# A change to a kernel

A Trainium2 kernel in raw Bass for eight cores. Each change is traced through the code before it is run; then its result is given, and at the end why.

## The inputs

The reference program's inputs, by name, type and shape, before any split over the cores:

~~~text
L0_attn_x: float32 [4, 1024, 256]
L0_attn_Wq: float32 [256, 256]
L0_attn_bq: float32 [256]
L0_attn_Wk: float32 [256, 256]
L0_attn_bk: float32 [256]
L0_attn_Wv: float32 [256, 256]
L0_attn_bv: float32 [256]
L0_attn_W1: float32 [256, 256]
L0_attn_b1: float32 [256]
L0_attn_W2: float32 [1024, 256]
L0_attn_b2: float32 [1024]
L0_attn_W3: float32 [256, 1024]
L0_attn_b3: float32 [256]
L0_ffn_Wq: float32 [256, 256]
L0_ffn_Wk: float32 [256, 256]
L0_ffn_Wv: float32 [256, 256]
L0_ffn_Wo: float32 [256, 256]
L0_ffn_g1: float32 [256]
L0_ffn_b1: float32 [256]
L0_ffn_g2: float32 [256]
L0_ffn_b2: float32 [256]
L0_ffn_Wg: float32 [256, 8]
L0_ffn_W1: float32 [8, 256, 128]
L0_ffn_W2: float32 [8, 128, 256]
~~~

## The kernel

This version passes the check below. Parts that the changes do not touch are left out, as marked.

~~~python
import math
from contextlib import ExitStack
import concourse.bass as bass
from concourse import mybir
ACT = mybir.ActivationFunctionType
ALU = mybir.AluOpType
AX = mybir.AxisListType
F32 = mybir.dt.float32
F32R = mybir.dt.float32r
BF16 = mybir.dt.bfloat16
U32 = mybir.dt.uint32
CORES = 8
P = 128
NB, S, D = 4, 1024, 256
HID = 1024
NH, DK = 16, 16
NE, EH = 8, 128
T = S // P
K = D // P
HALF = 512
C = S // HALF
TH = T // C
M2 = HID // P
LN_EPS = 1e-5
NORM_FLOOR = 1e-24
PARTS = 2
NPOS = 3
STACK = NPOS * DK
SHIFT_ROWS = 2
ROWS = 64
RING = 10
SLOTS = 4
VW = 32
QUARTER = HALF // 4
class LayerNorm:
    def __init__(self, sb, nc, name, mhalf, groups, once=None, twice=0):
        tiles, self.groups, self.mhalf = groups[-1].stop, groups, mhalf
        self.columns = [[0] * (g < (len(groups) if once is None else once)) + [1] * (g < twice)
                        for g in range(len(groups))]
        self.stats = sb(f"{name}_stats", [P, tiles, 6])
        self.mean_var = sb(f"{name}_mean_var", [P, tiles, 2])
        self.spread = sb(f"{name}_spread", [P, tiles, 2 if twice else 1])
        self.rstd = sb(f"{name}_rstd", [P, tiles, 2 if twice else 1])
        self.stats_done = nc.alloc_semaphore(f"{name}_stats_done")
        self.moments_done = nc.alloc_semaphore(f"{name}_moments_done")
        self.spread_done = nc.alloc_semaphore(f"{name}_spread_done")
        self.rstd_ready = nc.alloc_semaphore(f"{name}_rstd_ready")
    def tile_stats(self, dve, t, src):
        dve.bn_stats(self.stats[:, t, :], src).then_inc(self.stats_done, 1)
    def moments(self, dve, g):
        some = self.groups[g]
        dve.wait_ge(self.stats_done, some.stop)
        for t in some:
            dve.bn_aggr(self.mean_var[:, t, :], self.stats[:, t, :]).then_inc(self.moments_done, 1)
        dve.wait_ge(self.moments_done, some.stop)
        tiles = slice(some.start, some.stop)
        for u in self.columns[g]:
            scale, add = ((1.0, LN_EPS), (1.0 + LN_EPS, LN_EPS * LN_EPS))[u]
            dve.tensor_scalar(self.spread[:, tiles, u], self.mean_var[:, tiles, 1], scale, add, ALU.mult, ALU.add)\
                .then_inc(self.spread_done, 1)
    def roots(self, pool, g):
        some, columns = self.groups[g], self.columns[g]
        tiles, factors = slice(some.start, some.stop), slice(columns[0], columns[-1] + 1)
        pool.wait_ge(self.spread_done, sum(len(c) for c in self.columns[:g + 1]))
        pool.tensor_tensor(self.rstd[:, tiles, factors], self.spread[:, tiles, factors],
                           self.mhalf[:, 0:len(some) * len(columns)].rearrange("p (t u) -> p t u", u=len(columns)),
                           ALU.pow).then_inc(self.rstd_ready, 1)
    def wait_roots(self, eng, g):
        eng.wait_ge(self.rstd_ready, g + 1)
    def normalise(self, dve, t, dst, src, factor=0):
        return dve.tensor_scalar(dst, src, self.mean_var[:, t, 0:1], self.rstd[:, t, factor:factor + 1],
                                 ALU.subtract, ALU.mult)
def three_products(pe, out, w, m, first, last):
    pe.matmul(out, w[0], m[0], start=first, stop=False)
    pe.matmul(out, w[0], m[1], start=False, stop=False)
    return pe.matmul(out, w[1], m[0], start=False, stop=last)
def build(nc, a, out):
    with ExitStack() as ctx:
        def sb(name, shape, dt=F32):
            return ctx.enter_context(nc.sbuf_tensor(name, shape, dt))
        size = {F32: 4, F32R: 4, BF16: 2}
        def region(*layers):
            held, buffers = [], []
            for layer in layers:
                held.append(sum(math.prod(shape[1:]) * size[dt] for _, shape, dt in layer))
            for layer in layers[:-1]:
                with ExitStack() as layer_ctx:
                    buffers += [layer_ctx.enter_context(nc.sbuf_tensor(*buffer)) for buffer in layer]
            buffers += [sb(*buffer) for buffer in layers[-1]]
            if held[-1] < max(held):
                sb(f"{layers[-1][0][0]}_room", [P, (max(held) - held[-1]) // 4])
            return buffers
        def weight_pair(name, shape):
            hi = sb(f"{name}_hi", shape, F32R)
            lo, raw = region([(f"{name}_lo", shape, F32R)], [(f"{name}_raw", shape, F32)])
            return (hi, lo), raw
        def flat(buffer):
            return buffer[:, :, :].rearrange("p a b -> p (a b)")
        def semaphore(name):
            return nc.alloc_semaphore(name)
# ... lines 101 to 158 left out
        banks = ctx.enter_context(nc.psum_tensor("banks", [P, 8, HALF], F32))
        X, Y = 0, 4
# ... lines 161 to 177 left out
        loaded = {n: semaphore(f"{n}_loaded") for n in weights if n != "WqkT"}
        wqk_loaded = [semaphore(f"wqk_loaded{k}") for k in range(K)]
        turn = {n: i for i, n in enumerate(loaded)}
        first_hi_cut, first_cut = semaphore("wqk_hi_cut"), semaphore("wqk_cut")
        hi_cut, later_cut = (semaphore(f"weights_{n}") for n in ("hi_cut", "later_cut"))
        def load_weights(eng, n):
            eng.dma_start(weights[n][2][:, :, :], a[n].rearrange("(k p) n -> p k n", p=P))\
                .then_inc(loaded[n], 16)
        def cut_weights_hi(act, n):
            hi, lo, raw = weights[n]
            act.wait_ge(loaded[n], 16)
            act.activation(hi[:, :, :], raw[:, :, :], ACT.Copy).then_inc(hi_cut, 1)
        def cut_weights_lo(eng, n):
            hi, lo, raw = weights[n]
            eng.wait_ge(hi_cut, turn[n] + 1)
            eng.tensor_tensor(lo[:, :, :], raw[:, :, :], hi[:, :, :].bitcast(F32), ALU.subtract)\
                .then_inc(later_cut, 1)
        def wait_weights(pe, n):
            pe.wait_ge(later_cut, turn[n] + 1)
        ident_zeroed, ident_ready = semaphore("ident_zeroed"), semaphore("ident_ready")
        consts, ones_set = semaphore("consts_loaded"), semaphore("v_ones_set")
        rows_loaded, rows_spread, rows_copied = (semaphore(f"bias_rows_{n}") for n in ("loaded", "spread", "copied"))
# ... lines 200 to 207 left out
        x_loaded = [semaphore(f"x_loaded{g}") for g in range(PAIRS)]
        x_normed = semaphore("x_normed")
        xT_ready, xT_hi, xT_lo = (semaphore(f"xT_{n}") for n in ("ready", "hi", "lo"))
        qk_ready, qk_biased = semaphore("qk_ready"), semaphore("qk_biased")
        squared, floored, rnorm_ready = semaphore("squared"), semaphore("floored"), semaphore("rnorm_ready")
        q_scaled = semaphore("q_scaled")
        v_ready, v_hi, v_lo = semaphore("v_ready"), semaphore("v_hi"), semaphore("v_lo")
        fold_ready, fold_hi, fold_lo = semaphore("fold_ready"), semaphore("fold_hi"), semaphore("fold_lo")
        w1_rows_loaded, moved = semaphore("w1_rows_loaded"), semaphore("b1_moved_steps")
        qkT_ready, qkT_hi, qkT_lo = (semaphore(f"qkT_{n}") for n in ("ready", "hi", "lo"))
        tile_ready, f32_done = semaphore("tile_ready"), semaphore("f32_done")
        hi_done, lo_done = semaphore("hi_done"), semaphore("lo_done")
        o_ready, den_inverted, o_done = semaphore("o_ready"), semaphore("den_inverted"), semaphore("o_done")
        h3_ready, h3_biased, h3_normed = semaphore("h3_ready"), semaphore("h3_biased"), semaphore("h3_normed")
        x1_done = semaphore("x1_done")
        prepared, rows_zeroed = semaphore("buffers_prepared"), semaphore("last_rows_zeroed")
        wo_last_loaded, last_ready = semaphore("wo_last_loaded"), semaphore("last_heads_ready")
        wo_added, last_added = semaphore("wo_added"), semaphore("last_heads_added")
        last_scaled, last_part_added = semaphore("last_head_scaled"), semaphore("last_head_part_added")
        a_normed, z_done = semaphore("a_normed"), semaphore("z_done")
        unit_hi, rest_done, again_done = semaphore("unit_hi"), semaphore("rest_done"), semaphore("unit_again")
        unit_ready = semaphore("unit_ready")
        av_ready, av_copied, vh_ready = semaphore("av_ready"), semaphore("av_copied"), semaphore("vh_ready")
        q_loaded = [semaphore(f"q_loaded{n}") for n in range(SLOTS)]
        k_loaded = [semaphore(f"k_loaded{n}") for n in range(SLOTS)]
        shift_loaded = [semaphore(f"shift_loaded{n}") for n in range(SLOTS)]
        max_ready, max_read = semaphore("max_ready"), semaphore("max_read")
        shift_hi_done, shift_cut = semaphore("shift_hi_done"), semaphore("shift_cut")
        negated_done = semaphore("negated_done")
        st_ready, exp_done, pv_done = semaphore("st_ready"), semaphore("exp_done"), semaphore("pv_done")
        o_copied = semaphore("o_copied")
        inv_done = semaphore("inv_done")
        aoT_ready = semaphore("aoT_ready")
        aoT_hi, aoT_lo = semaphore("aoT_hi"), semaphore("aoT_lo")
        wo_ready, m_normed = semaphore("wo_ready"), semaphore("m_normed")
        xfT_ready, xf_done, xf_hi, xf_lo = (semaphore(f"xf_{n}") for n in ("ready", "done", "hi", "lo"))
        gate_ready, choose, gap_exp_done = semaphore("gate_ready"), semaphore("choose"), semaphore("gap_exp_done")
        up_ready, up_hi, up_lo = semaphore("up_ready"), semaphore("up_hi"), semaphore("up_lo")
        down_ready, y_summed, y_normed = semaphore("down_ready"), semaphore("y_summed"), semaphore("y_normed")
        part_scaled, part_added = semaphore("part_scaled"), semaphore("part_added")
        out_done, out_stored = semaphore("out_done"), semaphore("out_stored")
        CUT_P = [0, T]
        CUT_H1 = [2 * T, 2 * T + K + M2]
        CUT_H2 = [2 * T + K, 2 * T + 2 * K + M2]
        CUT_A = 2 * (T + K + M2)
        def bank_of(n):
            if n < 2 * T:
                return X + n % 4
            for c in range(C):
                if CUT_H1[c] <= n < CUT_H1[c] + K:
                    return Y + n - CUT_H1[c]
            return Y + (n - CUT_H2[0]) % 4 if n < CUT_H1[1] else X + (n - CUT_H2[1]) % 4
        AX_BANK = (X, Y + 2)
        UNITS = ((1, 0, 0, 2), (1, 1, 0, 3), (0, 0, 0, 0), (0, 1, 0, 1), (1, 0, 1, 2), (1, 1, 1, 3))
        EARLY_UNITS = 4
        AV_BANK = (4, 5, 0, 1)
        AGAIN_AT = (1, 2)
        def unit_block(n, at):
            which, m, c, _ = UNITS[n]
            return key_blocks[c][:, NPOS * m + at, :] if which else query_blocks[m][:, at, :]
        ST, ST_BANKS, PV = 4, 3, 7
        DIRECT = 2
        WO_BANK, LAST_BANK = 2, ((1, 6, 2, 0), (5, 3, 1, 6))
        GATE_BANK, UP_BANK, DOWN_BANK, FINAL_BANK = 6, (7, 0, 1), (2, 4), (7, 0, 1, 4)
        def last_out(n, t):
            return banks[:, LAST_BANK[n][t], 0:D]
# ... lines 274 to 286 left out
        TURNS = list(max_bank_turns())
        STEP = {turn: n + 1 for n, turn in enumerate(TURNS)}
        READ = {turn: n + 1 for n, turn in enumerate(t for t in TURNS if t[0] != "maxima")}
        LATE_BANK = {STEP["head", NH - 3]: 3, STEP["head", NH - 2]: 0, STEP["head", NH - 1]: 4}
        def max_bank(step):
            return LATE_BANK.get(step, 2 * ((step - 1) % 2))
        def wait_turn(eng, step):
            turn = TURNS[step - 1]
            if turn[0] == "maxima":
                eng.wait_ge(negated_done, turn[1] + 1)
            else:
                eng.wait_ge(max_read, READ[turn])
        def key_tile(s):
            return s // 2 + TH * (s % 2)
        def group_rows(g, many):
            return slice(ROWS * g, ROWS * g + many)
# ... lines 303 to 307 left out
            def load_keys(j, c):
                m, row, to = j // (NH // K), DK * (j % (NH // K)), ROWS * c
                sp.dma_start(k_stack[to:to + STACK, j % SLOTS, :].bitcast(F32),
                             key_blocks[c][row:row + DK, NPOS * m:NPOS * m + NPOS, :].bitcast(F32))\
                    .then_inc(k_loaded[j % SLOTS], 16)
            def load_queries(j):
                m, row = j // (NH // K), DK * (j % (NH // K))
                for g in range(2):
                    sp.dma_start(q_stack[ROWS * g:ROWS * g + STACK, j % SLOTS, :].bitcast(F32),
                                 query_blocks[m][row:row + DK, :, :].bitcast(F32)).then_inc(q_loaded[j % SLOTS], 16)
            def load_shift(j):
                sp.wait_ge(negated_done, j + 1)
                for g in range(2):
                    row = ROWS * g + STACK
                    sp.dma_start(q_stack[row:row + SHIFT_ROWS, j % SLOTS, :].bitcast(F32), negated[:, j % 2, :].bitcast(F32))\
                        .then_inc(shift_loaded[j % SLOTS], 16)
            def load_rows(g):
                two = slice(pairs[g].start, pairs[g].stop)
                sp.dma_start(x_in[:, two, :], xb[:, two, :]).then_inc(x_loaded[g], 16)
# ... lines 327 to 346 left out
            def wait_unit(n):
                sp.wait_ge(rest_done, n + 1)
                sp.wait_ge(again_done, n + 1)
# ... lines 350 to 382 left out
        def _(pool):
            pool.memset(mhalf[:, :], -0.5).then_inc(ident_zeroed, 1)
            pool.memset(ident[:, :], 0.0).then_inc(ident_zeroed, 1)
            pool.wait_ge(ident_zeroed, 2)
            pool.affine_select(out=ident[:, :], in_=ident[:, :], compare_op=ALU.not_equal, fill=1.0, base=0,
                               pattern=[[-1, P]], channel_multiplier=1).then_inc(ident_ready, 1)
            pool.memset(ones_line[:, :], 1.0).then_inc(ident_ready, 1)
# ... lines 390 to 422 left out
            def cut_shift(j):
                parts = shift_parts[:, j % 2, :].rearrange("p (n t) -> p n t", n=SHIFT_ROWS)
                pool.wait_ge(max_read, READ["tile", j, TH - 1])
                if j >= 2:
                    pool.wait_ge(max_ready, STEP["maxima", j - 2])
                pool.tensor_copy(parts[:, 0, :], maxima[:, j % 2, :]).then_inc(shift_hi_done, 1)
                pool.wait_ge(shift_hi_done, j + 1)
                pool.tensor_tensor(parts[:, 1, :], maxima[:, j % 2, :], parts[:, 0, :].bitcast(F32), ALU.subtract)\
                    .then_inc(shift_cut, 1)
            def head_values(j):
                if j >= 2:
                    pool.wait_ge(pv_done, 4 * (j - 1))
                pool.tensor_copy(vh[:, j % 2, :, 0:DK], rows_v[:, :, DK * j:DK * j + DK]).then_inc(vh_ready, 1)
# ... lines 436 to 458 left out
        def _(act):
            def cut_hi(n, hi):
                act.wait_ge(f32_done, n + 1)
                act.activation(hi, f32[:, n % 2, :], ACT.Copy).then_inc(hi_done, 1)
            def make(n, bank, func, **kw):
                if n < CUT_A:
                    act.wait_ge(tile_ready, n + 1)
                if n >= 2:
                    act.wait_ge(lo_done, n - 1)
                act.activation(f32[:, n % 2, :], banks[:, bank, :], func, **kw).then_inc(f32_done, 1)
            def x_transposed_hi(c):
                for k in range(K):
                    act.wait_ge(xT_ready, K * c + k + 1)
                    act.activation(xT[0][:, k, HALF * c:HALF * c + HALF], banks[:, X + K * c + k, :], ACT.Copy)\
                        .then_inc(xT_hi, 1)
            def values_hi(n):
                act.wait_ge(v_ready, n + 1)
                act.activation(v[0][:, 2 * n:2 * n + 2, 0:D], banks[:, X + n, :].rearrange("p (u d) -> p u d", u=2),
                               ACT.Copy).then_inc(v_hi, 1)
            def qk_transposed_hi(tiles):
                for n in tiles:
                    which, c, k = 1 - n // (C * K), n // K % 2, n % K
                    act.wait_ge(qkT_ready, n + 1)
                    act.activation((qT, kT)[which][0][:, k, HALF * c:HALF * c + HALF], banks[:, Y + n % 4, :],
                                   ACT.Copy).then_inc(qkT_hi, 1)
            def scale_q(c):
                act.wait_ge(rnorm_ready, c + 1)
                for t in halves[c]:
                    act.activation(qk[:, t, 0:D], qk[:, t, 0:D], ACT.Copy, scale=rnorm[:, t, 0:1])\
                        .then_inc(q_scaled, 1)
            def probabilities(c, tiles):
                for kt in tiles:
                    n = CUT_P[c] + kt
                    make(n, bank_of(n), ACT.Exp, scale=rnorm[:, kt, 1:2])
                    cut_hi(n, wide[0][:, kt, :])
            def hidden_1(c):
                for m in range(K):
                    n = CUT_H1[c] + m
                    make(n, bank_of(n), ACT.Relu, bias=b1_moved[:, 1, m:m + 1])
                    cut_hi(n, h1T[0][:, m, :])
            def hidden_2(c):
                for m in range(M2):
                    n = CUT_H2[c] + m
                    make(n, bank_of(n), ACT.Relu, bias=b2_col[:, m:m + 1])
                    cut_hi(n, wide[0][:, m, :])
# ... lines 504 to 546 left out
            def attention_input(c):
                for k in range(K):
                    n = CUT_A + K * c + k
                    act.wait_ge(tile_ready, n + 1)
                    make(n, AX_BANK[c] + k, ACT.Identity, bias=col["b1"][:, k:k + 1], scale=col["g1"][:, k:k + 1])
                    cut_hi(n, axT[0][:, k, HALF * c:HALF * c + HALF])
            def unit_first(n):
                which, m, c, bank = UNITS[n]
                act.wait_ge(unit_ready, n + 1)
                act.activation(unit_block(n, 0), banks[:, bank, :], ACT.Copy,
                               scale=1.0 if which else DK ** -0.5).then_inc(unit_hi, 1)
            def values_copied(n):
                act.wait_ge(av_ready, n + 1)
                act.activation(rows_v[:, 2 * n:2 * n + 2, :],
                               banks[:, AV_BANK[n], :].rearrange("p (u d) -> p u d", u=2), ACT.Copy)\
                    .then_inc(av_copied, 1)
# ... lines 563 to 573 left out
            def exponential(j, s):
                n = T * j + s
                act.wait_ge(st_ready, n + 1)
                if n >= RING:
                    act.wait_ge(pv_done, (n - RING) // 2 + 1)
                act.activation(probs[:, n % RING, :], banks[:, ST + n % ST_BANKS, :], ACT.Exp).then_inc(exp_done, 1)
            def copy_shift(j):
                step = STEP["maxima", j]
                act.wait_ge(max_ready, step)
                if j >= 2:
                    act.wait_ge(shift_loaded[(j - 2) % SLOTS], 16 * 2 * ((j - 2) // SLOTS + 1))
                act.activation(negated[:, j % 2, :], banks[0:SHIFT_ROWS * TH, max_bank(step), 0:P], ACT.Copy,
                               scale=-1.0)\
                    .then_inc(negated_done, 1)
            def copy_o(j):
                act.wait_ge(pv_done, 4 * (j + 1))
                if j >= 2:
                    act.wait_ge(max_ready, STEP["head", j - 2])
                act.activation(o_out[:, j % 2, :], banks[:, PV, 0:QUARTER], ACT.Copy).then_inc(o_copied, 1)
            def attention_hi(k):
                act.wait_ge(aoT_ready, k + 1)
                act.activation(aoT[0][:, k, :], banks[:, k, :], ACT.Copy).then_inc(aoT_hi, 1)
# ... lines 596 to 618 left out
            def expert_hi(e):
                act.wait_ge(up_ready, e + 1)
                act.activation(hidden[0][:, e, :], banks[:, UP_BANK[e % 3], :], ACT.Relu).then_inc(up_hi, 1)
            def expert_scaled(e):
                act.wait_ge(down_ready, 2 * (e + 1))
                if e >= 2:
                    act.wait_ge(part_added, e - 1)
                for u in range(2):
                    act.activation(moe_part[:, e % 2, u, :], banks[:, DOWN_BANK[e % 2] + 1, D * u:D * u + D], ACT.Copy,
                                   scale=cw[:, 2 + u, e:e + 1]).then_inc(part_scaled, 1)
# ... lines 629 to 639 left out
            def cut_lo(n, hi, lo):
                dve.wait_ge(hi_done, n + 1)
                dve.tensor_tensor(lo, f32[:, n % 2, :], hi.bitcast(F32), ALU.subtract).then_inc(lo_done, 1)
            def cut_many(first, tiles, dst):
                for m in tiles:
                    cut_lo(first + m, dst[0][:, m, :], dst[1][:, m, :])
            def attention_rows(c):
                for t in halves[c]:
                    bank = banks[:, (Y, X)[c] + t % 4, :]
                    dve.wait_ge(o_ready, t + 1)
                    dve.reciprocal(rden[:, t:t + 1], bank[:, D:D + 1]).then_inc(den_inverted, 1)
                    dve.wait_ge(den_inverted, t + 1)
                    dve.tensor_scalar(tok[:, t, :], bank[:, 0:D], rden[:, t:t + 1], None, ALU.mult)\
                        .then_inc(o_done, 1)
            def values_lo(n):
                two = slice(2 * n, 2 * n + 2)
                dve.wait_ge(v_hi, n + 1)
                dve.tensor_tensor(v[1][:, two, 0:D], banks[:, X + n, :].rearrange("p (u d) -> p u d", u=2), v[0][:, two, 0:D].bitcast(F32),
                                  ALU.subtract).then_inc(v_lo, 1)
            def floor_norms(c):
                half = slice(TH * c, TH * c + TH)
                dve.wait_ge(squared, 2 * TH * (c + 1))
                dve.tensor_scalar(ssq_floor[:, half, :], ssq[:, half, :], NORM_FLOOR, None, ALU.max)\
                    .then_inc(floored, 1)
            def qk_transposed_lo(n):
                which, c, k = 1 - n // (C * K), n // K % 2, n % K
                half = slice(HALF * c, HALF * c + HALF)
                dst = (qT, kT)[which]
                dve.wait_ge(qkT_hi, n + 1)
                dve.tensor_tensor(dst[1][:, k, half], banks[:, Y + n % 4, :], dst[0][:, k, half].bitcast(F32),
                                  ALU.subtract).then_inc(qkT_lo, 1)
            def mlp_rows(c, tiles):
                for t in tiles:
                    dve.wait_ge(h3_ready, t + 1)
                    dve.tensor_tensor(tok[:, t, :], banks[:, (X, Y)[c] + t % 4, 0:D], b3_row[:, :], ALU.add)\
                        .then_inc(h3_biased, 1)
                    dve.wait_ge(h3_biased, t + 1)
                    ln_out.tile_stats(dve, t, tok[:, t, :])
            def first_residual(g):
                ln_out.wait_roots(dve, g)
                for t in pairs[g]:
                    ln_out.normalise(dve, t, tok[:, t, :], tok[:, t, :]).then_inc(h3_normed, 1)
                for t in pairs[g]:
                    dve.wait_ge(h3_normed, t + 1)
                    dve.tensor_tensor(tok[:, t, :], tok[:, t, :], x_in[:, t, :], ALU.add).then_inc(x1_done, 1)
                for t in pairs[g]:
                    dve.wait_ge(x1_done, t + 1)
                    ln_z.tile_stats(dve, t, tok[:, t, :])
                ln_z.moments(dve, g)
            def attention_input(g):
                ln_z.wait_roots(dve, g)
                for t in pairs[g]:
                    ln_z.normalise(dve, t, a_rows[:, t, :], tok[:, t, :], 1).then_inc(a_normed, 1)
            def attention_input_lo(c):
                for k in range(K):
                    half = slice(HALF * c, HALF * c + HALF)
                    cut_lo(CUT_A + K * c + k, axT[0][:, k, half], axT[1][:, k, half])
            def unit_rest(n):
                which, m, c, bank = UNITS[n]
                dve.wait_ge(unit_hi, n + 1)
                dve.scalar_tensor_tensor(out=unit_block(n, 2 - which), in0=banks[:, bank, :],
                                         scalar=1.0 if which else DK ** -0.5, in1=unit_block(n, 0).bitcast(F32),
                                         op0=ALU.mult, op1=ALU.subtract).then_inc(rest_done, 1)
            def input_moments(g):
                dve.wait_ge(x_loaded[g], 16)
                for t in pairs[g]:
                    ln_in.tile_stats(dve, t, x_in[:, t, :])
                ln_in.moments(dve, g)
            def input_rows(g):
                ln_in.wait_roots(dve, g)
                for t in pairs[g]:
                    ln_in.normalise(dve, t, xn[:, t, :], x_in[:, t, :]).then_inc(x_normed, 1)
            def x_transposed_lo(c):
                half = slice(HALF * c, HALF * c + HALF)
                for k in range(K):
                    dve.wait_ge(xT_hi, K * c + k + 1)
                    dve.tensor_tensor(xT[1][:, k, half], banks[:, X + K * c + k, :], xT[0][:, k, half].bitcast(F32),
                                      ALU.subtract).then_inc(xT_lo, 1)
# ... lines 718 to 796 left out
            def tile_maximum(j, q):
                step = STEP["tile", j, q]
                dve.wait_ge(max_ready, step)
                if q == 0 and j >= 2:
                    dve.wait_ge(shift_cut, j - 1)
                dve.tensor_reduce(maxima[:, j % 2, q:q + 1], banks[:, max_bank(step):max_bank(step) + 2, :],
                                  AX.XY, ALU.max).then_inc(max_read, 1)
            def divide_head(j):
                step = STEP["head", j]
                turned = banks[:, max_bank(step), 0:P].rearrange("p (u r) -> p u r", u=TH)
                dve.wait_ge(max_ready, step)
                if j >= NH - DIRECT:
                    dve.reciprocal(inv_sum[:, j % 2, :], turned[:, :, DK]).then_inc(max_read, 1)
                    return
                dve.reciprocal(inv_sum[:, j % 2, :], turned[:, :, DK]).then_inc(inv_done, 1)
                dve.wait_ge(inv_done, j + 1)
                dve.tensor_tensor(o_rows[:, :, DK * j:DK * j + DK], turned[:, :, 0:DK],
                                  inv_sum[:, j % 2, :].unsqueeze(2).to_broadcast([P, TH, DK]), ALU.mult)\
                    .then_inc(max_read, 1)
            def attention_lo(k):
                dve.wait_ge(aoT_hi, k + 1)
                dve.tensor_tensor(aoT[1][:, k, :], banks[:, k, :], aoT[0][:, k, :].bitcast(F32), ALU.subtract)\
                    .then_inc(aoT_lo, 1)
            def add_wo(k, two):
                rows = z[:, 2 * two:2 * two + 2, :]
                dve.wait_ge(wo_ready, 2 * k + two + 1)
                if k > 0:
                    dve.wait_ge(wo_added, two + 1)
                dve.tensor_tensor(rows, banks[:, WO_BANK + two, :].rearrange("p (t d) -> p t d", t=2), rows, ALU.add)\
                    .then_inc(wo_added, 1)
# ... lines 827 to 845 left out
            def last_head_row(n, t):
                dve.wait_ge(max_read, READ["head", NH - DIRECT + n])
                dve.wait_ge(last_ready, TH * n + t + 1)
                dve.wait_ge(*((wo_added, K + t // 2 + 1), (last_added, t + 1))[n])
                dve.scalar_tensor_tensor(out=z[:, t, :], in0=last_out(n, t),
                                         scalar=inv_sum[:, n, t:t + 1], in1=z[:, t, :], op0=ALU.mult, op1=ALU.add)\
                    .then_inc(last_added, 1)
# ... lines 853 to 873 left out
            def after(step):
                dve.wait_ge(choose, step)
            def step(instruction):
                instruction.then_inc(choose, 1)
            def expert_lo(e):
                dve.wait_ge(up_hi, e + 1)
                dve.scalar_tensor_tensor(out=hidden[1][:, e, :], in0=banks[:, UP_BANK[e % 3], :], scalar=0.0,
                                         in1=hidden[0][:, e, :].bitcast(F32), op0=ALU.max, op1=ALU.subtract)\
                    .then_inc(up_lo, 1)
# ... lines 883 to 897 left out
            step(dve.reciprocal(share[:, :, 0], gap_sum[:, :]))
            after(13)
            step(dve.tensor_tensor(share[:, :, 1], gap_exp[:, :], share[:, :, 0], ALU.mult))
            for u in range(2):
                step(dve.tensor_tensor(picked[:, u, :, :], lane[:, :, :],
                                       top_lane[:, :, u:u + 1].to_broadcast([P, TH, NE]), ALU.is_equal))
            after(16)
            for u in range(2):
                step(dve.tensor_tensor(weighted[:, u, :, :], picked[:, u, :, :],
                                       share[:, :, u:u + 1].to_broadcast([P, TH, NE]), ALU.mult))
            after(18)
            step(dve.tensor_tensor(cw[:, :, :], weighted[:, 0, :, :], weighted[:, 1, :, :], ALU.add))
            after(19)
            def expert_row(e, t, bank, column, ready):
                dve.wait_ge(down_ready, ready)
                if e > 0:
                    dve.wait_ge(y_summed, 2 * (e - 1) + min(t, 1) + 1)
                if t >= 2:
                    dve.wait_ge(part_added, e)
                dve.scalar_tensor_tensor(out=y_rows[:, t, :], in0=banks[:, bank, column:column + D],
                                         scalar=cw[:, t, e:e + 1], in1=(y_rows if e else z)[:, t, :],
                                         op0=ALU.mult, op1=ALU.add).then_inc(y_summed, 1)
            expert_lo(1)
            expert_lo(2)
            for e in range(NE - 1):
                for t in range(2):
                    expert_row(e, t, DOWN_BANK[e % 2], D * t, 2 * e + 1)
                if e + 3 < NE:
                    expert_lo(e + 3)
            def output_moments(t):
                expert_row(NE - 1, t, FINAL_BANK[t], 0, 2 * (NE - 1) + t + 1)
                dve.wait_ge(y_summed, 2 * (NE - 1) + t + 1)
                ln_o.tile_stats(dve, t, y_rows[:, t, :])
                ln_o.moments(dve, t)
            def output_rows(t):
                ln_o.wait_roots(dve, t)
                ln_o.normalise(dve, t, y_rows[:, t, :], y_rows[:, t, :]).then_inc(y_normed, 1)
                dve.wait_ge(y_normed, t + 1)
                dve.tensor_tensor(y_rows[:, t, :], y_rows[:, t, :], tok[:, t, :], ALU.add).then_inc(out_done, 1)
            for t in range(TH):
                output_moments(t)
                if t > 0:
                    output_rows(t - 1)
            output_rows(TH - 1)
        @block.tensor
        def _(pe):
            def values(n):
                for u in range(2):
                    t = 2 * n + u
                    pe.wait_ge(fold_lo, 1)
                    for k in range(K):
                        mm = three_products(pe, banks[:, X + n, D * u:D * u + D],
                                            [w[:, k, P * t:P * t + P] for w in xT], [m[:, k, :] for m in wv],
                                            k == 0, k == K - 1)
                mm.then_inc(v_ready, 1)
            def transpose_qk(tiles):
                for n in tiles:
                    which, c, k = 1 - n // (C * K), n // K % 2, n % K
                    if n == 0:
                        pe.wait_ge(qk_biased, T)
                    if which == 0:
                        pe.wait_ge(q_scaled, TH * (c + 1))
                    if n >= 4:
                        pe.wait_ge(qkT_lo, n - 3)
                    for q in range(TH):
                        mm = pe.transpose(banks[:, Y + n % 4, P * q:P * q + P],
                                          qk[:, TH * c + q, D * which + P * k:D * which + P * k + P], ident[:, :])
                    mm.then_inc(qkT_ready, 1)
            def fold_values():
                wait_weights(pe, "Wv")
                wait_weights(pe, "W1T")
                for m in range(K):
                    for k in range(K):
                        mm = three_products(pe, banks[:, X, D * m:D * m + D], [w[:, k, P * m:P * m + P] for w in wv],
                                            [o[:, k, :] for o in w1], k == 0, k == K - 1)
                mm.then_inc(fold_ready, 1)
            def scores(c, tiles):
                for kt in tiles:
                    n = CUT_P[c] + kt
                    if n >= 4:
                        pe.wait_ge(f32_done, n - 3)
                    if n < 4:
                        pe.wait_ge(v_lo, n + 1)
                    if kt == 0:
                        pe.wait_ge(qkT_lo, C * K + K * (c + 1))
                    for k in range(K):
                        mm = three_products(pe, banks[:, bank_of(n), :], [w[:, k, P * kt:P * kt + P] for w in kT],
                                            [m[:, k, HALF * c:HALF * c + HALF] for m in qT], k == 0, k == K - 1)
                    mm.then_inc(tile_ready, 1)
            def attend(c):
                for t in halves[c]:
                    bank, q = banks[:, (Y, X)[c] + t % 4, 0:D + 2], t % TH
                    if t == 0:
                        pe.wait_ge(ones_set, 2)
                        pe.wait_ge(v_lo, T // 2)
                        pe.wait_ge(qkT_lo, 4 * K)
                    if t == TH:
                        pe.wait_ge(f32_done, 2 * T)
                    for kt in range(T):
                        if q == 0:
                            pe.wait_ge(lo_done, CUT_P[c] + kt + 1)
                        mm = three_products(pe, bank, [w[:, kt, P * q:P * q + P] for w in wide],
                                            [m[:, kt, :] for m in v], kt == 0, kt == T - 1)
                    mm.then_inc(o_ready, 1)
            def transpose_o(c):
                pe.wait_ge(o_done, TH * (c + 1))
                for k in range(K):
                    if c == 1:
                        pe.wait_ge(f32_done, CUT_H2[0] + 4 + k + 1)
                    for q in range(TH):
                        mm = pe.transpose(banks[:, Y + k, P * q:P * q + P], tok[:, TH * c + q, P * k:P * k + P],
                                          ident[:, :])
                    mm.then_inc(tile_ready, 1)
            def hidden_2(c):
                wait_weights(pe, "W2T")
                for m in range(M2):
                    n = CUT_H2[c] + m
                    if m == 0 and c == 0:
                        pe.wait_ge(f32_done, CUT_H1[0] + K)
                    if m < 4 and c == 1:
                        pe.wait_ge(h3_biased, m + 1)
                    if m >= 4:
                        pe.wait_ge(f32_done, n - 3)
                    for k in range(K):
                        pe.wait_ge(lo_done, CUT_H1[c] + k + 1)
                        mm = three_products(pe, banks[:, bank_of(n), :], [w[:, k, P * m:P * m + P] for w in w2],
                                            [h[:, k, :] for h in h1T], k == 0, k == K - 1)
                    mm.then_inc(tile_ready, 1)
            def mlp_out(c, tiles):
                wait_weights(pe, "W3T")
                for t in tiles:
                    bank, q = banks[:, (X, Y)[c] + t % 4, 0:D], t % TH
                    if t == 0:
                        pe.wait_ge(o_done, T)
                    if t == TH:
                        pe.wait_ge(f32_done, CUT_H1[1] + K)
                    for m in range(M2):
                        if q == 0:
                            pe.wait_ge(lo_done, CUT_H2[c] + m + 1)
                        mm = three_products(pe, bank, [h[:, m, P * q:P * q + P] for h in wide],
                                            [w[:, m, :] for w in w3], m == 0, m == M2 - 1)
                    mm.then_inc(h3_ready, 1)
            WARM = (14, 2, 3, 8)
            pe.wait_ge(ident_ready, 1)
            def transpose_x(c, many):
                for q in range(TH):
                    t = TH * c + q
                    if q == 2:
                        keep_warm(Y, many)
                    pe.wait_ge(x_normed, t + 1)
                    for k in range(K):
                        mm = pe.transpose(banks[:, X + K * c + k, P * q:P * q + P], xn[:, t, P * k:P * k + P], ident[:, :])
                        if q == TH - 1:
                            mm.then_inc(xT_ready, 1)
            def keep_warm(bank, many):
                for _ in range(many):
                    pe.transpose(banks[:, bank, 0:P], ident[:, :], ident[:, :])
            keep_warm(Y, WARM[0])
            pe.wait_ge(ident_ready, 2)
            pe.wait_ge(rows_loaded, 16)
            for n in range(2):
                mm = pe.matmul(banks[:, Y + 2 + n, :], ones_line[:, :], bias_line[:, HALF * n:HALF * n + HALF],
                               start=True, stop=True)
            mm.then_inc(rows_spread, 1)
            keep_warm(Y, WARM[1])
            transpose_x(0, WARM[2])
            keep_warm(Y, WARM[3])
            for t in range(T):
                if t == TH:
                    transpose_x(1, 0)
                    fold_values()
                if t == 2:
                    pe.wait_ge(rows_copied, 3)
                if t >= 4:
                    pe.wait_ge(qk_biased, t - 3)
                for k in range(K):
                    if t == 0:
                        pe.wait_ge(first_cut, k + 1)
                    if t % TH == 0:
                        pe.wait_ge(xT_lo, K * (t // TH) + k + 1)
                    mm = three_products(pe, banks[:, Y + t % 4, :], [w[:, k, P * t:P * t + P] for w in xT],
                                        [m[:, k, :] for m in wqk], k == 0, k == K - 1)
                mm.then_inc(qk_ready, 1)
            values(0)
            transpose_qk(range(2 * K))
            values(1)
            values(2)
            values(3)
            transpose_qk(range(2 * K, 3 * K))
            scores(0, range(T // 2))
            transpose_qk(range(3 * K, 4 * K))
            scores(0, range(T // 2, T))
            attend(0)
            scores(1, range(T))
            transpose_o(0)
            attend(1)
            hidden_2(0)
            transpose_o(1)
            mlp_out(0, range(TH))
            hidden_2(1)
            FILL_ROWS, FILL_LOADS, FILL_MAXIMA, FILL_TAIL = (8, 3), 6, 3, (14, 3, 5)
            def fill(bank, many):
                for _ in range(many):
                    pe.matmul(banks[:, bank, :], uqk[0][:, 0, 0:P], uqk[0][:, 1, :], start=True, stop=True)
            def attention_input(c):
                for q in range(TH):
                    t = TH * c + q
                    if c == 1 and q >= 2:
                        fill(Y, FILL_ROWS[q - 2])
                    pe.wait_ge(a_normed, t + 1)
                    if c == 1 and q == 0:
                        pe.wait_ge(h3_biased, T)
                    for k in range(K):
                        mm = pe.transpose(banks[:, AX_BANK[c] + k, P * q:P * q + P], a_rows[:, t, P * k:P * k + P],
                                          ident[:, :])
                        if q == TH - 1:
                            mm.then_inc(tile_ready, 1)
            def project_unit(n):
                which, m, c, bank = UNITS[n]
                pe.wait_ge(lo_done, CUT_A + K * (c + 1))
                if n >= EARLY_UNITS:
                    pe.wait_ge(rest_done, n - EARLY_UNITS + 1)
                first = D * which + P * m
                for k in range(K):
                    mm = three_products(pe, banks[:, bank, :], [w[:, k, first:first + P] for w in uqk],
                                        [x[:, k, HALF * c:HALF * c + HALF] for x in axT], k == 0, k == K - 1)
                mm.then_inc(unit_ready, 1)
            def project_values(n):
                if AV_BANK[n] >= Y:
                    pe.wait_ge(h3_biased, TH + n + 1)
                else:
                    pe.wait_ge(rest_done, n + 1)
                for u in range(2):
                    t = 2 * n + u
                    for k in range(K):
                        mm = three_products(pe, banks[:, AV_BANK[n], D * u:D * u + D],
                                            [w[:, k, P * t:P * t + P] for w in axT], [m[:, k, :] for m in uv],
                                            k == 0, k == K - 1)
                mm.then_inc(av_ready, 1)
            mlp_out(1, (4,))
            attention_input(0)
            mlp_out(1, (5, 6, 7))
            wait_weights(pe, "Uqk")
            wait_weights(pe, "Uv")
            for n in range(EARLY_UNITS):
                project_unit(n)
            attention_input(1)
            project_values(0)
            project_values(1)
            project_unit(4)
            project_unit(5)
            project_values(2)
            project_values(3)
            def max_tile(j, q):
                step, slot = STEP["tile", j, q], j % SLOTS
                if q == 0:
                    pe.wait_ge(q_loaded[slot], 16 * 2 * (j // SLOTS + 1))
                    pe.wait_ge(k_loaded[slot], 16 * C * (j // SLOTS + 1))
                if step <= 2:
                    pe.wait_ge((av_copied, rest_done)[step - 1], (T // 2, len(UNITS))[step - 1])
                else:
                    wait_turn(pe, step - 2)
                for g in range(2):
                    rows = group_rows(g, STACK)
                    mm = pe.matmul(banks[:, max_bank(step) + g, :], q_stack[rows, slot, P * q:P * q + P],
                                   k_stack[rows, slot, :], start=True, stop=True)
                mm.then_inc(max_ready, 1)
            def transpose_maxima(j):
                step = STEP["maxima", j]
                wait_turn(pe, step - 2)
                pe.wait_ge(shift_cut, j + 1)
                pe.transpose(banks[0:SHIFT_ROWS * TH, max_bank(step), 0:P], shift_parts[:, j % 2, :].bitcast(F32), ident[:, :])\
                    .then_inc(max_ready, 1)
            def transposed_scores(j, s):
                n, slot, rows, column = T * j + s, j % SLOTS, group_rows(s % 2, STACK + SHIFT_ROWS), P * (s // 2)
                if s == 0:
                    pe.wait_ge(shift_loaded[slot], 16 * 2 * (j // SLOTS + 1))
                if n >= ST_BANKS:
                    pe.wait_ge(exp_done, n - ST_BANKS + 1)
                pe.matmul(banks[:, ST + n % ST_BANKS, :], k_stack[rows, slot, column:column + P], q_stack[rows, slot, :],
                          start=True, stop=True).then_inc(st_ready, 1)
            def weigh_values(j, s):
                pe.wait_ge(exp_done, T * j + s + 1)
                if s == 0:
                    pe.wait_ge(vh_ready, j + 1)
                    if j > 0:
                        pe.wait_ge(o_copied, j)
                for u in range(4):
                    mm = pe.matmul(banks[VW * u:VW * u + VW, PV, 0:QUARTER], vh[:, j % 2, key_tile(s), :],
                                   probs[:, (T * j + s) % RING, QUARTER * u:QUARTER * u + QUARTER],
                                   start=s == 0, stop=s == T - 1)
                if s % 2 == 1:
                    mm.then_inc(pv_done, 1)
            def transpose_head(j):
                step = STEP["head", j]
                pe.wait_ge(o_copied, j + 1)
                wait_turn(pe, step - 2)
                pe.transpose(banks[:, max_bank(step), 0:P], o_out[:, j % 2, :], ident[:, :]).then_inc(max_ready, 1)
            def last_head(n):
                pe.wait_ge(wo_last_loaded, 16 * TH)
                for u in range(TH):
                    if (n, u) == (0, 1):
                        pe.wait_ge(exp_done, NH * T - 2)
                    if (n, u) == (0, 2):
                        pe.wait_ge(wo_added, K + 1)
                    if (n, u) == (0, 3):
                        pe.wait_ge(max_read, READ["head", NH - DIRECT])
                    if n == 1 and u >= 2:
                        pe.wait_ge(last_added, u - 1)
                    pe.matmul(last_out(n, u), o_out[VW * u:VW * u + DK, n, :], wo_last[VW * u:VW * u + DK, n, 0:D],
                              start=True, stop=True).then_inc(last_ready, 1)
            def wo_rows(k, two):
                pe.wait_ge(aoT_lo, k + 1)
                if k > 0:
                    pe.wait_ge(wo_added, two + 1)
                for t in (2 * two, 2 * two + 1):
                    mm = three_products(pe, banks[:, WO_BANK + two, D * (t % 2):D * (t % 2) + D],
                                        [w[:, k, P * t:P * t + P] for w in aoT], [m[:, k, :] for m in uo],
                                        True, True)
                mm.then_inc(wo_ready, 1)
            def transpose_o_rows(k):
                for u in range(TH):
                    mm = pe.transpose(banks[:, k, P * u:P * u + P], o_rows[:, u, P * k:P * k + P], ident[:, :])
                mm.then_inc(aoT_ready, 1)
            fill(PV, FILL_LOADS)
            for q in range(TH):
                max_tile(0, q)
                fill(PV, FILL_MAXIMA)
            transpose_maxima(0)
            for q in range(TH):
                max_tile(1, q)
                fill(PV, FILL_MAXIMA)
            pe.wait_ge(prepared, 4)
            for j in range(NH):
                more = j + 2 < NH
                for i in range(T // 2):
                    transposed_scores(j, 2 * i)
                    transposed_scores(j, 2 * i + 1)
                    if i == 1 and j + 1 < NH:
                        transpose_maxima(j + 1)
                    if i == 3 and j > 0:
                        transpose_head(j - 1)
                    if more:
                        max_tile(j + 2, i)
                    for s in (2 * i - 4, 2 * i - 3):
                        if s >= 0:
                            weigh_values(j, s)
                        elif j > 0:
                            weigh_values(j - 1, T + s)
                    if (j, i) == (NH - 2, 2):
                        pe.wait_ge(negated_done, NH)
                        transpose_o_rows(0)
                    if (j, i) == (NH - 2, 3):
                        wait_weights(pe, "Uo")
                        wo_rows(0, 0)
                    if (j, i) == (NH - 1, 0):
                        pe.wait_ge(rows_zeroed, 1)
                        pe.wait_ge(max_read, READ["head", NH - 3])
                        transpose_o_rows(1)
                        wo_rows(0, 1)
                    if (j, i) == (NH - 1, 2):
                        wo_rows(1, 0)
                    if (j, i) == (NH - 1, 3):
                        wo_rows(1, 1)
            last_head(0)
            for s in range(T - 4, T):
                weigh_values(NH - 1, s)
            pe.wait_ge(exp_done, NH * T)
            transpose_head(NH - 1)
            pe.wait_ge(wo_added, 2 * K)
            last_head(1)
            fill(PV, FILL_TAIL[0])
            for q in range(TH):
                if q == 2:
                    fill(PV, FILL_TAIL[1])
                pe.wait_ge(m_normed, q + 1)
                for k in range(K):
                    mm = pe.transpose(banks[:, k, P * q:P * q + P], m_rows[:, q, P * k:P * k + P], ident[:, :])
                    if q == TH - 1:
                        mm.then_inc(xfT_ready, 1)
            fill(PV, FILL_TAIL[2])
            pe.wait_ge(xf_done, K)
            for t in range(TH):
                for k in range(K):
                    mm = pe.matmul(banks[:, GATE_BANK, NE * t:NE * t + NE], xf32[:, k, P * t:P * t + P], wg[:, k, :],
                                   start=k == 0, stop=k == K - 1)
            mm.then_inc(gate_ready, 1)
            def expert_up(e):
                if e >= 3:
                    pe.wait_ge(up_lo, e - 2)
                for k in range(K):
                    mm = three_products(pe, banks[:, UP_BANK[e % 3], :], [w[:, k, EH * e:EH * e + EH] for w in u1],
                                        [m[:, k, :] for m in xfT], k == 0, k == K - 1)
                mm.then_inc(up_ready, 1)
            def expert_down(e):
                pe.wait_ge(up_lo, e + 1)
                if e >= 2:
                    pe.wait_ge(y_summed, 2 * (e - 1))
                    pe.wait_ge(part_scaled, 2 * (e - 1))
                for t in range(TH):
                    bank, column = ((DOWN_BANK[e % 2] + t // 2, D * (t % 2)), (FINAL_BANK[t], 0))[e == NE - 1]
                    mm = three_products(pe, banks[:, bank, column:column + D], [h[:, e, P * t:P * t + P] for h in hidden],
                                        [w[:, e, :] for w in u2], True, True)
                    if t % 2 == 1 or e == NE - 1:
                        mm.then_inc(down_ready, 1)
            wait_weights(pe, "U1")
            pe.wait_ge(xf_lo, K)
            for e in range(3):
                expert_up(e)
            wait_weights(pe, "U2")
            for e in range(NE):
                expert_down(e)
                if e + 3 < NE:
                    expert_up(e + 3)
def layout(inputs):
    import numpy as np
    a = {n.removeprefix("L0_attn_"): np.asarray(v) for n, v in inputs.items() if n.startswith("L0_attn_")}
    f = {n.removeprefix("L0_ffn_"): np.asarray(v) for n, v in inputs.items() if n.startswith("L0_ffn_")}
    arrays = {"WqkT": np.concatenate([a["Wq"].T, a["Wk"].T], axis=1)}
    arrays |= {f"W{n}T": a[f"W{n}"].T for n in "123"} | {n: a[n] for n in ("Wv", "W1")}
    arrays["bias_line"] = np.concatenate([a[n] for n in ("bq", "bk", "bv", "b3")]).reshape(1, -1)
    arrays |= {"Uqk": np.concatenate([f["Wq"], f["Wk"]], axis=1), "Uv": f["Wv"], "Uo": f["Wo"], "Ug": f["Wg"]}
    arrays |= {"U1": f["W1"].transpose(1, 0, 2).reshape(D, -1), "U2": f["W2"].reshape(-1, D)}
    arrays["columns"] = np.concatenate([v.reshape(-1, P).T for v in (a["b1"], a["b2"], f["g1"], f["b1"], f["g2"], f["b2"])],
                                       axis=1)
    return {n: np.ascontiguousarray(v) for n, v in arrays.items()}, a["x"]
def kernel(**inputs):
    import numpy as np
    import concourse.bacc as bacc
    from concourse.bass_utils import run_bass_kernel_spmd
    nc = bacc.Bacc("TRN2", target_bir_lowering=False, num_devices=CORES)
    shared, x = layout(inputs)
    shapes = {n: v.shape for n, v in shared.items()} | {"x": (S, D)}
    aps = {n: nc.dram_tensor(f"in_{n}", shape, F32, kind="ExternalInput").ap() for n, shape in shapes.items()}
    out = nc.dram_tensor("out", [HALF, D], F32, kind="ExternalOutput").ap()
    build(nc, aps, out)
    maps = []
    for core in range(CORES):
        b, c = divmod(core, C)
        own_first = np.concatenate([x[b, HALF * c:], x[b, :HALF * c]])
        maps.append({f"in_{n}": v for n, v in shared.items()} | {"in_x": np.ascontiguousarray(own_first)})
    run = run_bass_kernel_spmd(nc, maps, core_ids=list(range(CORES)))
    return np.stack([np.concatenate([run.results[C * b + c]["out"] for c in range(C)]) for b in range(NB)])
~~~

## The check

Each version is built for the chip and then run in the instruction-level simulator with its race detector on. The run must end, and the outputs must be finite and agree with the reference within bounds. A version can fail by a data race, a semaphore race, a deadlock, NaN or inf, wrong values, a read of memory that it has not written, or a refusal by the build. The simulator fills memory that was never written with NaN and refuses most reads of bytes that still belong to an earlier tile. The race detector takes semaphore waits and drains, with what follows from them, as order. Queue order serves between TensorE's matmuls and transposes, except in the row-tile case below; on another engine it does not order a compute instruction's write after an earlier compute instruction's read, whatever the distance. It also counts as data races, when nothing orders them, two engines on one PSUM bank and 32-partition quadrant, reads included; two matmuls from different row tiles of one tiling mode into one bank and quadrant; and two Pool instructions in which different Q7 cores both read or both write the same 16 partitions, the cores being counted from each operand's start partition. A wait on an engine's compute instruction covers its earlier compute instructions. Most reads of SBUF or PSUM bytes last written under another tensor's name are refused, padding included.

## Change 1, to the kernel above

~~~diff
--- before.py
+++ after.py
@@ -1095,7 +1095,7 @@
             transpose_o(1)
             mlp_out(0, range(TH))
             hidden_2(1)
-            FILL_ROWS, FILL_LOADS, FILL_MAXIMA, FILL_TAIL = (8, 3), 6, 3, (14, 3, 5)
+            FILL_ROWS, FILL_LOADS, FILL_MAXIMA, FILL_TURN, FILL_TAIL = (8, 3), 8, 3, 5, (14, 3, 5)
             def fill(bank, many):
                 for _ in range(many):
                     pe.matmul(banks[:, bank, :], uqk[0][:, 0, 0:P], uqk[0][:, 1, :], start=True, stop=True)
@@ -1219,14 +1219,15 @@
                 for u in range(TH):
                     mm = pe.transpose(banks[:, k, P * u:P * u + P], o_rows[:, u, P * k:P * k + P], ident[:, :])
                 mm.then_inc(aoT_ready, 1)
-            fill(PV, FILL_LOADS)
+            fill(ST, FILL_LOADS)
             for q in range(TH):
                 max_tile(0, q)
-                fill(PV, FILL_MAXIMA)
+                fill(ST, FILL_MAXIMA)
+            fill(ST, FILL_TURN)
             transpose_maxima(0)
             for q in range(TH):
                 max_tile(1, q)
-                fill(PV, FILL_MAXIMA)
+                fill(ST, FILL_MAXIMA)
             pe.wait_ge(prepared, 4)
             for j in range(NH):
                 more = j + 2 < NH
~~~

### Trace

1. Hunks in order.
 - Constants: `FILL_LOADS` goes 6 to 8 and `FILL_TURN` = 5 appears.
 - `fill(PV, FILL_LOADS)` becomes `fill(ST, FILL_LOADS)`: bank 7 to bank 4, ahead of `max_tile(0, 0)`.
 - Fills between `max_tile(0, q)`: bank 7 to bank 4, three each.
 - New `fill(ST, FILL_TURN)` before `transpose_maxima(0)`: bank 4, five matmuls.
 - Fills between `max_tile(1, q)`: bank 7 to bank 4.
 No semaphore changes, and no buffer is added.

2. Constants. The tuple has five names and five values: (8, 3), 8, 3, 5, (14, 3, 5). `FILL_ROWS[q - 2]` still indexes 0 and 1, and `FILL_TAIL` still has three entries. `ST, ST_BANKS, PV = 4, 3, 7` is bound before the tensor block. Operands of `fill` are `uqk[0][:, 0, 0:P]` and `uqk[0][:, 1, :]` with 512 columns, one full bank, F32R on both sides. `wait_weights(pe, "Uqk")` precedes them. Legal and initialised.

3. First fill, bank 4. Who touched bank 4 last? With `AV_BANK = (4, 5, 0, 1)`, `project_values(0)` writes bank 4 with t = 0 and 1, then increments `av_ready` to 1. The reader is ACT's `values_copied(0)`: `act.wait_ge(av_ready, n + 1)`, then an activation from `banks[:, AV_BANK[n], :]` into `rows_v`, incrementing `av_copied`. So eight TensorE writes of bank 4 come after that read in intent. Does TensorE wait for `av_copied` before them?

4. TensorE waits between `project_values(0)` and the first fill, in order:
 - `project_values(0)`: `h3_biased` >= 5, on DVE, before its own write.
 - `project_values(1)`: bank 5, `h3_biased` >= 6.
 - `project_unit(4)`: `lo_done` >= CUT_A + 4 and `rest_done` >= 1.
 - `project_unit(5)`: the same `lo_done`, `rest_done` >= 2.
 - `project_values(2)`: bank 0, `rest_done` >= 3.
 - `project_values(3)`: bank 1, `rest_done` >= 4.
 Then `fill(ST, 8)`. The `av_copied` wait is in `max_tile`: `if step <= 2: pe.wait_ge((av_copied, rest_done)[step - 1], ...)`. For step 1 this asks `av_copied` >= 4, but it is issued after the eight matmuls.

5. Could one of those waits cover the read indirectly? `rest_done` >= 4 means `unit_rest(3)` ended, which waited for `unit_hi` >= 4, that is `unit_first(3)` on ACT. Unit 3 is among the four early units, projected before `attention_input(1)` and thus before `project_values(0)`. `lo_done` >= CUT_A + 4 rests on ACT's last `cut_hi` of `attention_input(1)`, whose `tile_ready` also comes before `project_values(0)` on TensorE. ACT would cover the read only if `values_copied(0)` were queued ahead of one of these, against the order in which TensorE produces them. The ACT call order is left out, so this is not certain; no printed wait needs that order. The units produced after `project_values(0)`, 4 and 5, would need `rest_done` >= 5 or 6, first asked at step 2.

6. The old bank for comparison. Bank 7 was last read by `make` for `AX_BANK[1] + 1` = 7, n = CUT_A + 3. `lo_done` >= CUT_A + 4 implies `hi_done` and `f32_done` for that n, so bank 7 was free at the fill. Bank 4 has no such line.

7. Fills after `max_tile(0, 0)`. By then `av_copied` >= 4 has been waited for, so all four `values_copied` are over. Between q = 0 and 3, at `FILL_TURN`, and across head 1, bank 4 has no reader: `exponential` reads bank 4 only after `st_ready` >= 1, raised by `transposed_scores(0, 0)`, later on the same queue. Ordered.

8. Fill against the score matmul in bank 4. `fill` contracts all 128 rows, while `transposed_scores(0, 0)` uses 50 rows from row 0. Are these different row tiles of one mode? The full-array matmul is not a row tile of the 64-row mode, so queue order serves. The score matmul has `start=True` and overwrites what the fill left. `max_bank` gives banks 0 to 3 for steps 1 to 9, apart from bank 4. Values are unharmed here.

9. Bank 7 without fills. `weigh_values(0, 0)` starts with `start=s == 0` in each of four column quadrants, so no later result depends on fill data. Nothing read the filler's result.

10. Weighing. The one fault is step 4: TensorE writes bank 4, all four quadrants, while ACT may still be reading it for `rows_v`. The Trainium skill's PSUM page calls for semaphore guards by bank × quadrant, and the check counts such an unordered pair. Values may also be spoiled, but the missing order is met first. The remaining chance of passing rests on the unseen ACT order. Forecast: a data race between `fill(ST, FILL_LOADS)` and `values_copied(0)`.

Verdict before the run: it fails with a data race (chance of passing: 9 in 100).

### Result

The version failed with a data race.

~~~text
PsumBankConflict: PSUM bank conflict (core 0): PE WRITE(banks) and the earlier Activation READ(banks) both use PSUM bank 4, partitions 0-31, and nothing orders them: the earlier instruction is Activation instruction #140 and engine PE is only synchronized with Activation instructions through #139.
Prior Instruction I-761 : ACT Activation wait:S[av_ready]>=1 out=[dt.float32@rows_v_set:[[2048, 128], [1, 512]]] in=[dt.float32@banks_set+2048:[[4096, 128], [1, 512]], 0, 1, 0] func=ActivationFunctionType.Copy  update:S[av_copied]++1
Current Instruction I-3140 :  PE Matmult out=[dt.float32@banks_set+2048:[[4096, 128], [1, 512]]] in=[dt.float32r@wqk_hi_set+512:[[1024, 128], [1, 512]], dt.float32r@wqk_hi_set:[[1024, 128], [1, 128]]] start_tensor_calc=True stop_tensor_calc=True tile_size=(128, 128) tile_position=(0, 0) 
~~~

## Trying a fix

Steps 3 to 5 found it: I-761 is `values_copied(0)`, Activation #140; I-3140 is a matmul of `fill(ST, FILL_LOADS)` in bank 4, with PE synchronized only through #139. The repair needs `av_copied` >= 1 before that fill, since `max_tile(0, 0)` asks too late.

~~~diff
--- before.py
+++ after.py
@@ -1220,4 +1220,5 @@
                     mm = pe.transpose(banks[:, k, P * u:P * u + P], o_rows[:, u, P * k:P * k + P], ident[:, :])
                 mm.then_inc(aoT_ready, 1)
+            pe.wait_ge(av_copied, 1)
             fill(ST, FILL_LOADS)
             for q in range(TH):
~~~

The count 1 belongs to the read of bank 4, likely the first of the four copies on ACT; later increments follow it in order. No new cycle arises, because `max_tile(0, 0)` already asks for 4 with only fills in between. Later fills sit behind that wait, and `start=True` discards their data. The left-out ACT call order and a fault hidden behind the first one are the remaining risks, both small. Chance of passing: 94 in 100.

The patched version passed the check.

The run shows that the check finds no error once `av_copied` >= 1 stands ahead of the first fills; the patched version was not run on a chip. The patch cures the missing order and keeps bank 4 and every count of the change. It rules out any overlap of the eight fills with the first value copy. The place of `values_copied(0)` among the ACT calls was a guess at left-out lines, marked as likely. No other printed fill needs the wait.

## Why change 1 failed

The rule that decides the case is in the check's description: two engines on one PSUM bank and quadrant, reads included, need an order. Before the change these fills wrote bank 7, whose last ACT read, `make` for CUT_A + 3, is covered by `lo_done` >= CUT_A + 4.

A chip would be exposed too: the skill's PSUM page says TensorE writes against ScalarE reads of one bank × quadrant raise `PSUM_COLLISION` and spoil the read, and an early fill could overwrite the values. Not run there.

The trace in hindsight. The forecast was right, and steps 3 and 4 decided it. Recounted, the waits (5, 6, 1, 2, 3, 4 and CUT_A + 4), the 50 score rows and bank 7 agree with the code. Step 5 left open the ACT order, which is not printed; the message settles that no wait before the fill covers the read. Step 7 took step 1 as the first tile of head 0, though the definition of `max_bank_turns` is left out. No second fault was named, and the pass of the patched version showed none.

To carry over. When filler matmuls are moved to another PSUM bank, find the last accesses to that bank by other engines, reads and writes alike, and check that the TensorE waits covering them are issued before the first filler, not in the call that follows.
